# A change to a kernel

A Trainium2 kernel in raw Bass. Each change is traced through the code before it is run; then its result is given, and at the end why.

## The inputs

From the reference program:

~~~python
kernel_name = 'mk_adj_ffn_d1_adj_r2_58db5b'
~~~

The reference program's inputs, by name, type and shape:

~~~text
x: float32 [16, 512, 256]
adj: float32 [16, 512, 512]
L0_gnn_W1: float32 [512, 256]
L0_gnn_b1: float32 [512]
L0_gnn_gamma: float32 [512]
L0_gnn_beta: float32 [512]
L0_gnn_W2: float32 [256, 512]
L0_gnn_b2: float32 [256]
L0_ffn_router_w: float32 [256, 4]
L0_ffn_router_b: float32 [4]
L0_ffn_expert_w: float32 [4, 256, 256]
L0_ffn_expert_b: float32 [4, 256]
L0_ffn_out_w: float32 [256, 256]
L0_ffn_out_b: float32 [256]
L0_ffn_norm_w: float32 [256]
~~~

## The kernel

This version passes the check below. Parts that the changes do not touch are left out, as marked.

~~~python
from contextlib import ExitStack
import concourse.bass as bass
from concourse import mybir
ALU = mybir.AluOpType
ACT = mybir.ActivationFunctionType
F32 = mybir.dt.float32
F16 = mybir.dt.float16
BF16 = mybir.dt.bfloat16
I32 = mybir.dt.int32
X = mybir.AxisListType.X
RMAX = bass.bass_isa.ReduceOp.max
P = 128
# ... lines 13 to 15 left out
A2S = 2.0 ** -9
# ... lines 17 to 19 left out
def build(nc, x, adj, wrow, w1t, b1, gamma, beta, w2t, b2, rw, rb, ew, eb, ow, ob, nw, out):
    N, C, D = x.shape
    DH = w1t.shape[1]
    NE = ew.shape[1]
    CT, KD, KH = C // P, D // P, DH // P
    CG = 2
    assert (C, D, DH, NE) == (512, 256, 512, 4)
    with ExitStack() as ctx:
        def sb(name, shape, dt):
            return ctx.enter_context(nc.sbuf_tensor(name, shape, dt))
# ... lines 30 to 37 stand in the diff
        w2g = sb("w2g", [P, KH, D], F32)
        ewf = sb("ewf", [P, KD, NE * D], F32)
        owf = sb("owf", [P, KD, D], F32)
        rwf = sb("rwf", [P, KD, NE], F32)
        w1h, w1l = sb("w1h", [P, KD, DH], F16), sb("w1l", [P, KD, DH], F16)
        w2h, w2l = sb("w2h", [P, KH, D], F16), sb("w2l", [P, KH, D], F16)
        ewh, ewl = sb("ewh", [P, KD, NE * D], F16), sb("ewl", [P, KD, NE * D], F16)
        owh, owl = sb("owh", [P, KD, D], F16), sb("owl", [P, KD, D], F16)
# ... lines 46 to 53 stand in the diff
        brow = sb("brow", [1, NE * D], F32)
        bwrow = sb("bwrow", [1, D], F32)
        ebias = sb("ebias", [P, NE * D], BF16)
# ... lines 57 to 64 left out
        ksc = sb("ksc", [P, 8], F32)
# ... lines 66 to 70 left out
        tri = sb("tri", [P, CT, NE, NE], F32)
# ... lines 72 to 74 left out
        xin = sb("xin", [P, CT, D], F32)
        adjin = sb("adjin", [P, CT, C], F32)
        h16 = sb("h16", [P, CT, C], F16)
        ht16 = sb("ht16", [P, CT, C], F16)
        wcur = sb("wcur", [P, CT, 3], BF16)
        xbn = sb("xbn", [P, CT, 6], F32)
        xmv = sb("xmv", [P, CT, 2], F32)
# ... lines 82 to 87 stand in the diff
        a1h, a1l = sb("a1h", [P, CT, D], F16), sb("a1l", [P, CT, D], F16)
        a2h, a2l = sb("a2h", [P, KD, C], F16), sb("a2l", [P, KD, C], F16)
# ... lines 90 to 96 left out
        vh, vl = sb("vh", [P, CT, D], F16), sb("vl", [P, CT, D], F16)
        uh, ul = sb("uh", [P, CT, D], F16), sb("ul", [P, CT, D], F16)
        x1 = sb("x1", [P, CT, D], F32)
        ybn = sb("ybn", [P, CT, 6], F32)
        ymv = sb("ymv", [P, CT, 2], F32)
        yve, yrs, ynm, ynb = (sb(n, [P, CT], F32) for n in ("yve", "yrs", "ynm", "ynb"))
        x1k = sb("x1k", [P, CT, D], F32)
        x2 = sb("x2", [P, CT, D], F32)
        x2o = sb("x2o", [P, CT, D], F32)
        xth, xtl = sb("xth", [P, KD, C], F16), sb("xtl", [P, KD, C], F16)
        spare = sb("spare", [P, 1], F32)
        lg = sb("lg", [P, CT, NE], F32)
        ldf, tie, beat = (sb(n, [P, CT, NE, NE], F32) for n in ("ldf", "tie", "beat"))
        rank, lsel, arg, th, wt, mask = (sb(n, [P, CT, NE], F32) for n in ("rank", "lsel", "arg", "th", "wt", "mask"))
        lsum = sb("lsum", [P, CT], F32)
        silu = sb("silu", [P, 4, 512], F32)
        comb = sb("comb", [P, CT, D], F32)
# ... lines 114 to 119 left out
        w_in, c_pool, c_dve, c_act, c_pe = (sem(n) for n in ("w_in", "c_pool", "c_dve", "c_act", "c_pe"))
        x_in, adj_in, out_st = sem("x_in"), sem("adj_in"), sem("out_st")
        ht_rdy, a3_rdy, hnt_rdy = sem("ht_rdy"), sem("a3_rdy"), sem("hnt_rdy")
        a1_rdy, a2_rdy, v_rdy, u_rdy, b3_rdy = (sem(n) for n in ("a1_rdy", "a2_rdy", "v_rdy", "u_rdy", "b3_rdy"))
        xt_rdy, ct_rdy, o_rdy = sem("xt_rdy"), sem("ct_rdy"), sem("o_rdy")
        d_rdy, lg_rdy = sem("d_rdy"), sem("lg_rdy")
        e_rdy = sem("e_rdy")
        ht_cp, a1_hi, relu_dn, hn_dn, hnt_hi, u_hi, x2_dn, sq_dn, xn_dn = (
            sem(n) for n in ("ht_cp", "a1_hi", "relu_dn", "hn_dn", "hnt_hi", "u_hi", "x2_dn", "sq_dn", "xn_dn"))
        a2_hi, v_hi, xt_hi, ct_hi = (sem(n) for n in ("a2_hi", "v_hi", "xt_hi", "ct_hi"))
        xs_hi, th_dn = sem("xs_hi"), sem("th_dn")
        silu_dn = sem("silu_dn")
        h_made, be_max, be_dn, xs_lo, xstat, lg_dn, arg_dn, mask_dn = (
            sem(n) for n in ("h_made", "be_max", "be_dn", "xs_lo", "xstat", "lg_dn", "arg_dn", "mask_dn"))
        d_step = sem("d_step")
        r_step = sem("r_step")
        a1_lo, z_dn, hbn_dn, hstat, hnt_lo, u_lo, x1_dn, ybn_dn, xbn_dn, yf_dn = (
            sem(n) for n in ("a1_lo", "z_dn", "hbn_dn", "hstat", "hnt_lo", "u_lo", "x1_dn", "ybn_dn", "xbn_dn", "yf_dn"))
        ystat = sem("ystat")
        a2_lo, v_lo, xt_lo, ct_lo, y_dn = (sem(n) for n in ("a2_lo", "v_lo", "xt_lo", "ct_lo", "y_dn"))
        comb_st = sem("comb_st")
# ... lines 141 to 147 stand in the diff
            body(eng, 0, True, False, True)
            with eng.Fori(1, N - 1) as g:
# ... lines 150 to 153 left out
        NWEIGHTS = 14
        @block.sync
        def _(sp):
            sp.dma_start(xin[:, :, :], x[0].rearrange("(t p) d -> p t d", p=P)).then_inc(x_in, 16)
            sp.dma_start(adjin[:, :, :], adj[0].rearrange("(t p) e -> p t e", p=P)).then_inc(adj_in, 16)
            for dst, src in (
# ... lines 160 to 162 left out
                (ewf[:, :, :].rearrange("p k (e h) -> p k e h", e=NE), ew.rearrange("(k p) e h -> p k e h", p=P)),
                (owf[:, :, :], ow.rearrange("(k p) h -> p k h", p=P)),
# ... lines 165 to 180 stand in the diff
                        sp.wait_ge(out_rdy, 2 * f + j + 1)
                        sp.dma_start(out[f].rearrange("(t p) d -> p t d", p=P)[:, CG * j:CG * j + CG, :],
                                     outb[:, CG * j:CG * j + CG, :]).then_inc(out_st, 16)
            steps(sp, body, None)
            sp.wait_ge(out_st, 32 * N)
        @block.gpsimd
        def _(gp):
            tt = nc.gpsimd.tensor_tensor
# ... lines 189 to 199 left out
            def root(stat, mv, ve, rs, nm, nb, sem_st, g, per, k, s, stat_per, stat_k):
                gp.wait_ge(stat, stat_per * g + stat_k)
                tt(ve[:, s], mv[:, s, 1], epsln[:, s], ALU.add).then_inc(sem_st, 1)
                tt(nm[:, s], mv[:, s, 0], mone[:, s], ALU.mult).then_inc(sem_st, 1)
                gp.wait_ge(sem_st, per * g + k + 2)
                tt(rs[:, s], ve[:, s], mhalf[:, s], ALU.pow).then_inc(sem_st, 1)
                gp.wait_ge(sem_st, per * g + k + 3)
                tt(nb[:, s], nm[:, s], rs[:, s], ALU.mult).then_inc(sem_st, 1)
            ALL = slice(0, CT)
            def prep_x(g, again=True):
                if again:
# ... lines 211 to 238 stand in the diff
                if ffn:
                    gp.wait_ge(sq_dn, 4 * f + 4)
                    tt(yms[:, :], yss[:, :], invd[:, :], ALU.mult).then_inc(rr_st, 1)
                    gp.wait_ge(rr_st, 3 * f + 1)
                    tt(yme[:, :], yms[:, :], epsrms[:, :], ALU.add).then_inc(rr_st, 1)
# ... lines 244 to 250 stand in the diff
                        gp.wait_ge(yf_dn, 4 * f + CG * j + CG)
                        tt(outb[:, s, :], yf[:, s, :], x1k[:, s, :], ALU.add).then_inc(out_rdy, 1)
                if prep:
                    make_xb(g + 1)
                if ffn:
                    gp.wait_ge(out_st, 32 * f + 32)
            steps(gp, body, None)
# ... lines 258 to 278 stand in the diff
            def hi_rows(dst, src, t, scale, s_hi):
                af(dst, src, ACT.Copy, scale=scale).then_inc(s_hi, 1)
            def expert(act, f, i):
                act.wait_ge(e_rdy, 8 * f + i + 1)
                if i >= 4:
                    act.wait_ge(comb_st, 16 * f + 4 * ((i - 4) // 2) + 4)
                af(silu[:, i % 4, :], bank[E_BANK[i]][:, :], ACT.Silu, scale=ksc[:, 2:3]).then_inc(silu_dn, 1)
# ... lines 286 to 295 left out
            def v_part(act, g, j):
                act.wait_ge(v_rdy, 2 * g + j + 1)
                af(vh[:, CG * j:CG * j + CG, :], bank[V_BANK[j]][:, :].rearrange("p (t d) -> p t d", t=CG),
                   ACT.Copy, scale=VS).then_inc(v_hi, 1)
            def ct_part(act, f, j):
                act.wait_ge(ct_rdy, 2 * f + j + 1)
                af(cth[:, :, 256 * j:256 * j + 256], bank[CT_BANK[j]][:, :].rearrange("p (k c) -> p k c", k=KD),
                   ACT.Copy).then_inc(ct_hi, 1)
            def squares(act, f, j):
                act.wait_ge(y_dn, 2 * f + j + 1)
                for t in range(CG * j, CG * j + CG):
# ... lines 307 to 312 stand in the diff
                    if ffn:
                        act.wait_ge(be_max, g)
                    for k in range(CT):
                        act.wait_ge(ht_rdy, 4 * g + k + 1)
# ... lines 317 to 333 stand in the diff
                        af(xth[:, :, 256 * j:256 * j + 256],
                           bank[XT_BANK[j]][:, :].rearrange("p (k c) -> p k c", k=KD),
                           ACT.Copy, scale=XS).then_inc(xt_hi, 1)
                if conv:
# ... lines 338 to 371 stand in the diff
                if ffn:
                    ct_part(act, f, 0)
                if conv:
                    v_part(act, g, 1)
                if ffn:
                    ct_part(act, f, 1)
                    squares(act, f, 0)
                if conv:
# ... lines 380 to 386 stand in the diff
            steps(act, body, None)
        @block.vector
        def _(dve):
            v = nc.vector
            TT, TS, STT = v.tensor_tensor, v.tensor_scalar, v.scalar_tensor_tensor
            own = sem("dve_setup")
            count = [0]
            def done(ins):
# ... lines 395 to 400 stand in the diff
                    dve.wait_ge(u_rdy, 2 * g)
                TS(h16[:, :, :], adjin[:, :, :], 0.0, None, ALU.not_equal).then_inc(h_made, 1)
            def prep_x_stats(g):
                dve.wait_ge(x_in, 16 * g + 16)
                for t in range(CT):
                    v.bn_stats(xbn[:, t, :], xin[:, t, :]).then_inc(xbn_dn, 1)
# ... lines 407 to 414 left out
            def prep_x_lo(g):
                dve.wait_ge(xs_hi, g + 1)
                STT(xsl[:, :, :], xn[:, :, :], XS, xsh[:, :, :], ALU.mult, ALU.subtract).then_inc(xs_lo, 1)
            prep_h(0, again=False)
            prep_x_stats(0)
            prep_x_aggr(0, again=False)
            done(v.memset(mags[:, :], 0.0))
            done(v.memset(ones[:, :], 1.0))
            done(v.memset(ebias[:, :], 0.0))
            done(v.memset(vbias[:, :], 0.0))
# ... lines 425 to 433 stand in the diff
                if scale != 1.0:
                    done(TS(mags[0:rows, col:col + 1], mags[0:rows, col:col + 1], scale, None, ALU.mult))
            magnitude(0, w1f[:, :, :].rearrange("p k n -> p (k n)"), P, KD * DH, 1.0)
            magnitude(1, w2g[:, :, :].rearrange("p k n -> p (k n)"), P, KH * D, 1.0)
            magnitude(2, ewf[:, :, :].rearrange("p k n -> p (k n)"), P, KD * NE * D, 1.0)
# ... lines 439 to 473 left out
            for i, (full, hi, lo) in enumerate(((w1f, w1h, w1l), (w2g, w2h, w2l), (ewf, ewh, ewl),
                                                (owf, owh, owl), (rwf, rwh, rwl))):
                ins = STT(lo[:, :, :], full[:, :, :], wsc[:, i:i + 1], hi[:, :, :], ALU.mult, ALU.subtract)
                if i < 4:
# ... lines 478 to 494 stand in the diff
            def h_stats(g, t):
                dve.wait_ge(relu_dn, 4 * g + t + 1)
                v.bn_stats(hbn[:, t, :], r[:, t, :]).then_inc(hbn_dn, 1)
            def h_aggr(g, t):
                v.bn_aggr(hmv[:, t, :], hbn[:, t, :]).then_inc(hstat, 1)
            def hnt_part(g, t):
                dve.wait_ge(hnt_hi, 4 * g + t + 1)
                STT(hntl[:, t, :], bank[HNT_BANK[t]][:, :], HS, hnth[:, t, :], ALU.mult, ALU.subtract).then_inc(hnt_lo, 1)
# ... lines 503 to 507 left out
            def ct_part(f, j):
                dve.wait_ge(ct_hi, 2 * f + j + 1)
                s = slice(256 * j, 256 * j + 256)
                TT(ctl[:, :, s], bank[CT_BANK[j]][:, :].rearrange("p (k c) -> p k c", k=KD), cth[:, :, s],
                   ALU.subtract).then_inc(ct_lo, 1)
            def y_part(f, j):
                dve.wait_ge(o_rdy, 2 * f + j + 1)
                if j == 0:
                    dve.wait_ge(x2o_dn, f + 1)
# ... lines 517 to 522 stand in the diff
                    dve.wait_ge(ht_cp, 4 * g + 4)
# ... lines 524 to 546 stand in the diff
                        s = slice(256 * j, 256 * j + 256)
# ... lines 548 to 624 stand in the diff
                    ct_part(f, 1)
                    y_part(f, 0)
                if conv:
# ... lines 628 to 667 stand in the diff
            mm = nc.tensor.matmul
            def three(outp, lh, ll, rh, rl, first, last):
                mm(outp, lh, rh, start=first, stop=False)
                mm(outp, lh, rl, start=False, stop=False)
                return mm(outp, ll, rh, start=False, stop=last)
            pe.wait_ge(w_in, 16 * NWEIGHTS)
            for k in range(KH):
                ins = mm(bank[0][0:1, 0:D], bet[:, k:k + 1], w2f[:, k, :], start=(k == 0), stop=(k == KH - 1))
            ins.then_inc(c_pe, 1)
            def experts(f, t):
                for p in range(2):
                    i = 2 * t + p
                    b = bank[E_BANK[i]][:, :]
                    if i == 2:
                        pe.wait_ge(lg_dn, f + 1)
                    if i >= 3:
                        pe.wait_ge(silu_dn, 8 * f + i - 2)
                    mm(b, ones[:, :], ebias[:, 512 * p:512 * p + 512], start=True, stop=False)
                    for k in range(KD):
                        ins = three(b, xth[:, k, P * t:P * t + P], xtl[:, k, P * t:P * t + P],
                                    ewh[:, k, 512 * p:512 * p + 512], ewl[:, k, 512 * p:512 * p + 512], False, k == KD - 1)
                    ins.then_inc(e_rdy, 1)
# ... lines 690 to 707 left out
            def transposed_comb(f, j):
# ... lines 709 to 711 left out
                for k in range(KD):
                    for t in range(CG):
                        ins = nc.tensor.transpose(bank[CT_BANK[j]][:, 256 * k + P * t:256 * k + P * t + P],
                                                  comb[:, CG * j + t, P * k:P * k + P], ident[:, :])
                ins.then_inc(ct_rdy, 1)
            def out_product(f, j):
                pe.wait_ge(ct_lo, 2 * f + j + 1)
                for t in range(CG * j, CG * j + CG):
                    b = bank[O_BANK[j]][:, D * (t % CG):D * (t % CG) + D]
                    for k in range(KD):
# ... lines 722 to 735 stand in the diff
                    pe.wait_ge(h_made, g + 1)
                    for k in range(CT):
                        if ffn:
# ... lines 739 to 747 stand in the diff
                            ins = nc.tensor.transpose(bank[HT_BANK[k]][:, 0:256].bitcast(F16)[:, P * c:P * c + P],
# ... lines 749 to 756 stand in the diff
                        pe.wait_ge(x1_dn, 4 * g)
                    for t in range(CT):
                        for k in range(CT):
                            ins = mm(bank[D_BANK][:, 4 * t:4 * t + 3], ht16[:, k, P * t:P * t + P], wcur[:, k, :],
                                     start=(k == 0), stop=(k == CT - 1))
                    ins.then_inc(d_rdy, 1)
                if ffn:
                    for j in range(2):
                        pe.wait_ge(x2_dn, 4 * f + CG * j + CG)
                        for k in range(KD):
                            for t in range(CG):
                                ins = nc.tensor.transpose(bank[XT_BANK[j]][:, 256 * k + P * t:256 * k + P * t + P],
# ... lines 769 to 781 stand in the diff
                        for k in range(KD):
                            ins = three(bank[R_BANK][:, NE * t:NE * t + NE], xth[:, k, P * t:P * t + P],
                                        xtl[:, k, P * t:P * t + P], rwh[:, k, :], rwl[:, k, :], k == 0, k == KD - 1)
                    ins.then_inc(lg_rdy, 1)
                    experts(f, 0)
                if conv:
                    pe.wait_ge(a2_lo, 2 * g + 2)
                    for t in range(CT):
                        for k in range(KD):
                            ins = three(bank[A3_BANK[t]][:, :], a2h[:, k, P * t:P * t + P], a2l[:, k, P * t:P * t + P],
# ... lines 792 to 802 stand in the diff
                    transposed_h(g, 3)
                    v_tile(g, 2)
                if ffn:
                    transposed_comb(f, 0)
                if conv:
                    v_tile(g, 3)
                if ffn:
# ... lines 810 to 822 stand in the diff
def kernel(x, adj, L0_gnn_W1, L0_gnn_b1, L0_gnn_gamma, L0_gnn_beta, L0_gnn_W2, L0_gnn_b2, L0_ffn_router_w,
           L0_ffn_router_b, L0_ffn_expert_w, L0_ffn_expert_b, L0_ffn_out_w, L0_ffn_out_b, L0_ffn_norm_w):
# ... lines 825 to 857 left out
~~~

## The check

Each version is built for the chip and then run in the instruction-level simulator with its race detector on. The run must end, and the outputs must be finite and agree with the reference within bounds. A version can fail by a data race, a semaphore race, a deadlock, NaN or inf, wrong values, a read of memory that it has not written, or a refusal by the build. The simulator fills memory that was never written with NaN and refuses most reads of bytes that still belong to an earlier tile. The race detector takes semaphore waits and drains, with what follows from them, as order. Queue order serves between TensorE's matmuls and transposes, except in the row-tile case below; on another engine it does not order a compute instruction's write after an earlier compute instruction's read, whatever the distance. It also counts as data races, when nothing orders them, two engines on one PSUM bank and 32-partition quadrant, reads included; two matmuls from different row tiles of one tiling mode into one bank and quadrant; and two Pool instructions in which different Q7 cores both read or both write the same 16 partitions, the cores being counted from each operand's start partition. A wait on an engine's compute instruction covers its earlier compute instructions. Most reads of SBUF or PSUM bytes last written under another tensor's name are refused, padding included.

## Change 1, to the kernel above

~~~diff
--- before.py
+++ after.py
@@ -30,8 +30,8 @@
         def sem(name):
             return ctx.enter_context(nc.semaphore(name))
         bank = [ctx.enter_context(nc.psum_tensor(f"bank{i}", [P, 512], F32)) for i in range(8)]
-        HT_BANK, A1_BANK, D_BANK, A2_BANK = (0, 2, 3, 1), (0, 2), 4, (3, 1)
-        A3_BANK, HNT_BANK, V_BANK, U_BANK, B3_BANK = (0, 2, 3, 1), (4, 0, 4, 0), (1, 2), (3, 4), (1, 4)
+        HT_BANK, A1_BANK, D_BANK, A2_BANK = (0, 3, 4, 1), (0, 3), 2, (4, 1)
+        A3_BANK, HNT_BANK, V_BANK, U_BANK, B3_BANK = (0, 3, 4, 1), (2, 0, 2, 0), (1, 2), (3, 4), (1, 2)
         XT_BANK, R_BANK, E_BANK, CT_BANK, O_BANK = (5, 6), 7, (5, 6, 7, 5, 6, 7, 5, 6), (7, 5), (6, 7)
         w1f = sb("w1f", [P, KD, DH], F32)
         w2f = sb("w2f", [P, KH, D], F32)
@@ -46,8 +46,7 @@
         rwh, rwl = sb("rwh", [P, KD, NE], F16), sb("rwl", [P, KD, NE], F16)
         gam, bet = sb("gam", [P, KH], F32), sb("bet", [P, KH], F32)
         b1b = sb("b1b", [P, DH], F32)
-        b2b = sb("b2b", [P, CT, D], F32)
-        obb = sb("obb", [P, CT, D], F32)
+        b2b, obb = sb("b2b", [P, D], F32), sb("obb", [P, D], F32)
         nwb = sb("nwb", [P, D], F32)
         rbb = sb("rbb", [P, CT, NE], F32)
         ebrow = sb("ebrow", [1, NE * D], F32)
@@ -82,6 +81,7 @@
         xve, xrs, xnm, xnb = (sb(n, [P, CT], F32) for n in ("xve", "xrs", "xnm", "xnb"))
         xn = sb("xn", [P, CT, D], F32)
         xsh, xsl = sb("xsh", [P, CT, D], F16), sb("xsl", [P, CT, D], F16)
+        xsum = sb("xsum", [P, CT, D], F32)
         xb = sb("xb", [P, CT, D], F32)
         deg, dmax, be = (sb(n, [P, CT], F32) for n in ("deg", "dmax", "be"))
         dsum, dclip, drec, dn, dna, dnb = (sb(n, [P, CT], F32) for n in ("dsum", "dclip", "drec", "dn", "dna", "dnb"))
@@ -141,7 +141,7 @@
         xrs_st, yrs_st = sem("xrs_st"), sem("yrs_st")
         hrs_st = sem("hrs_st")
         rr_st = sem("rr_st")
-        xb_st = sem("xb_st")
+        xs_sum, xb_dn = sem("xs_sum"), sem("xb_dn")
         w_cur, x1_kept, x2o_dn = sem("w_cur"), sem("x1_kept"), sem("x2o_dn")
         out_rdy = sem("out_rdy")
         def steps(eng, body, prep):
@@ -165,16 +165,16 @@
                 (rwf[:, :, :], rw.rearrange("(k p) e -> p k e", p=P)),
                 (ebrow[:, :], eb), (wf[:, :, :], wrow),
                 (b1b[:, :], b1.to_broadcast([P, DH])),
-                (b2b[:, 0, :], b2.to_broadcast([P, D])), (obb[:, 0, :], ob.to_broadcast([P, D])),
+                (b2b[:, :], b2.to_broadcast([P, D])), (obb[:, :], ob.to_broadcast([P, D])),
                 (nwb[:, :], nw.to_broadcast([P, D])), (rbb[:, 0, :], rb.to_broadcast([P, NE])),
             ):
                 sp.dma_start(dst, src).then_inc(w_in, 16)
             def body(sp, g, conv, ffn, prep):
                 if prep:
+                    sp.wait_ge(xs_sum, g + 1)
+                    sp.dma_start(xin[:, :, :], x[g + 1].rearrange("(t p) d -> p t d", p=P)).then_inc(x_in, 16)
                     sp.wait_ge(h_made, g + 1)
                     sp.dma_start(adjin[:, :, :], adj[g + 1].rearrange("(t p) e -> p t e", p=P)).then_inc(adj_in, 16)
-                    sp.wait_ge(xb_st, 2 * g + 2)
-                    sp.dma_start(xin[:, :, :], x[g + 1].rearrange("(t p) d -> p t d", p=P)).then_inc(x_in, 16)
                 if ffn:
                     f = g - 1
                     for j in range(2):
@@ -211,28 +211,32 @@
                     gp.wait_ge(d_rdy, g)
                 root(xstat, xmv, xve, xrs, xnm, xnb, xrs_st, g, 4, 0, ALL, 1, 1)
                 nc.gpsimd.tensor_copy(wcur[:, :, :], wparts[:, g, :, :]).then_inc(w_cur, 1)
-            def make_xb(g, again=True):
+            def sum_x(g, again=True):
                 gp.wait_ge(xn_dn, 4 * g + 4)
                 if again:
+                    gp.wait_ge(xb_dn, g)
+                tt(xsum[:, :, :], xin[:, :, :], xn[:, :, :], ALU.add).then_inc(xs_sum, 1)
+            def make_xb(g, again=True):
+                if again:
                     gp.wait_ge(x1_dn, 4 * g)
-                tt(xb[:, :, :], xin[:, :, :], xn[:, :, :], ALU.add).then_inc(xb_st, 1)
-                gp.wait_ge(xb_st, 2 * g + 1)
-                tt(xb[:, :, :], xb[:, :, :], b2b[:, :, :], ALU.add).then_inc(xb_st, 1)
+                gp.wait_ge(xs_sum, g + 1)
+                tt(xb[:, :, :], xsum[:, :, :], b2b[:, :].unsqueeze(1).to_broadcast([P, CT, D]), ALU.add).then_inc(xb_dn, 1)
             gp.wait_ge(c_dve, 1)
             nc.gpsimd.partition_all_reduce(pmax[:, :], mags[:, :], P, RMAX).then_inc(c_pool, 1)
+            gp.wait_ge(w_in, 16 * NWEIGHTS)
             gp.wait_ge(c_dve, 2)
             prep_x(0, again=False)
+            sum_x(0, again=False)
             make_xb(0, again=False)
             def body(gp, g, conv, ffn, prep):
                 f = g - 1
-                if ffn:
-                    gp.wait_ge(x2_dn, 4 * f + 4)
-                    if not prep:
-                        gp.wait_ge(out_rdy, 2 * f)
-                    tt(x2o[:, :, :], x2[:, :, :], obb[:, :, :], ALU.add).then_inc(x2o_dn, 1)
-                    nc.gpsimd.tensor_copy(x1k[:, :, :], x1[:, :, :]).then_inc(x1_kept, 1)
                 if prep:
                     prep_x(g + 1)
+                if ffn:
+                    gp.wait_ge(x2_dn, 4 * f + 4)
+                    tt(x2o[:, :, :], x2[:, :, :], obb[:, :].unsqueeze(1).to_broadcast([P, CT, D]), ALU.add).then_inc(x2o_dn, 1)
+                if prep:
+                    sum_x(g + 1)
                 if conv:
                     for t in range(CT):
                         root(hstat, hmv, hve, hrs, hnm, hnb, hrs_st, g, 16, 4 * t, slice(t, t + 1), 4, t + 1)
@@ -244,7 +248,8 @@
                     gp.wait_ge(rr_st, 3 * f + 2)
                     tt(yrr[:, :], yme[:, :], mhalf[:, :], ALU.pow).then_inc(rr_st, 1)
                 if conv:
-                    root(ystat, ymv, yve, yrs, ynm, ynb, yrs_st, g, 4, 0, ALL, 1, 1)
+                    for j in range(2):
+                        root(ystat, ymv, yve, yrs, ynm, ynb, yrs_st, g, 8, 4 * j, slice(CG * j, CG * j + CG), 2, j + 1)
                 if ffn:
                     for j in range(2):
                         s = slice(CG * j, CG * j + CG)
@@ -258,21 +263,24 @@
         @block.scalar
         def _(act):
             af = nc.scalar.activation
-            def prep_x(g, again=True):
-                act.wait_ge(xrs_st, 4 * g + 4)
-                if again:
-                    act.wait_ge(xb_st, 2 * g)
-                    act.wait_ge(xs_lo, g)
-                for t in range(CT):
+            def prep_x(g, tiles, again=True):
+                if tiles[0] == 0:
+                    act.wait_ge(xrs_st, 4 * g + 4)
+                    if again:
+                        act.wait_ge(xs_sum, g)
+                        act.wait_ge(xs_lo, g)
+                for t in tiles:
                     af(xn[:, t, :], xin[:, t, :], ACT.Identity, bias=xnb[:, t:t + 1],
                        scale=xrs[:, t:t + 1]).then_inc(xn_dn, 1)
+            def prep_x_hi(g, again=True):
                 act.wait_ge(xn_dn, 4 * g + 4)
                 if again:
                     act.wait_ge(a1_rdy, 2 * g)
                 af(xsh[:, :, :], xn[:, :, :], ACT.Copy, scale=XS).then_inc(xs_hi, 1)
             act.wait_ge(c_pool, 8)
             af(ysq[:, 0:1], epsln[:, 0:1], ACT.Silu).then_inc(c_act, 1)
-            prep_x(0, again=False)
+            prep_x(0, range(CT), again=False)
+            prep_x_hi(0, again=False)
             act.wait_ge(c_dve, 3)
             for i, (full, hi) in enumerate(((w1f, w1h), (w2g, w2h), (ewf, ewh), (owf, owh), (rwf, rwh))):
                 af(hi[:, :, :], full[:, :, :], ACT.Copy, scale=wsc[:, i:i + 1]).then_inc(c_act, 1)
@@ -307,6 +315,16 @@
                     if t > 0:
                         act.wait_ge(sq_dn, 4 * f + t)
                     af(ysq[:, :], y[:, t, :], ACT.Square, accum_out=yss[:, t:t + 1]).then_inc(sq_dn, 1)
+            def a1_part(act, g, j):
+                act.wait_ge(a1_rdy, 2 * g + j + 1)
+                for e in range(CG * j, CG * j + CG):
+                    af(a1h[:, e, :], bank[A1_BANK[j]][:, D * (e % CG):D * (e % CG) + D], ACT.Copy,
+                       scale=be[:, e:e + 1]).then_inc(a1_hi, 1)
+            def x2_part(act, f, j):
+                act.wait_ge(yrs_st, 8 * f + 4 * j + 4)
+                for t in range(CG * j, CG * j + CG):
+                    af(x2[:, t, :], x1[:, t, :], ACT.Identity, bias=ynb[:, t:t + 1],
+                       scale=yrs[:, t:t + 1]).then_inc(x2_dn, 1)
             def body(act, g, conv, ffn, prep):
                 f = g - 1
                 if conv:
@@ -317,17 +335,14 @@
                         af(ht16[:, k, :], bank[HT_BANK[k]][:, 0:256].bitcast(F16), ACT.Copy,
                            accum_out=deg[:, k:k + 1]).then_inc(ht_cp, 1)
                 if ffn:
-                    act.wait_ge(yrs_st, 4 * f + 4)
-                    for t in range(CT):
-                        af(x2[:, t, :], x1[:, t, :], ACT.Identity, bias=ynb[:, t:t + 1],
-                           scale=yrs[:, t:t + 1]).then_inc(x2_dn, 1)
+                    x2_part(act, f, 0)
                 if conv:
                     act.wait_ge(be_dn, g + 1)
-                    for e in range(CT):
-                        if e % CG == 0:
-                            act.wait_ge(a1_rdy, 2 * g + e // CG + 1)
-                        af(a1h[:, e, :], bank[A1_BANK[e // CG]][:, 256 * (e % CG):256 * (e % CG) + 256], ACT.Copy,
-                           scale=be[:, e:e + 1]).then_inc(a1_hi, 1)
+                    a1_part(act, g, 0)
+                if ffn:
+                    x2_part(act, f, 1)
+                if conv:
+                    a1_part(act, g, 1)
                 if ffn:
                     for j in range(2):
                         act.wait_ge(xt_rdy, 2 * f + j + 1)
@@ -338,34 +353,42 @@
                     for k in range(KD):
                         act.wait_ge(a2_rdy, 2 * g + k + 1)
                         af(a2h[:, k, :], bank[A2_BANK[k]][:, :], ACT.Copy, scale=A2S).then_inc(a2_hi, 1)
-                if ffn:
+                if prep:
+                    prep_x(g + 1, range(CT))
+                if ffn:
+                    expert(act, f, 0)
                     act.wait_ge(arg_dn, f + 1)
                     af(th[:, :, :], arg[:, :, :], ACT.Tanh).then_inc(th_dn, 1)
-                    expert(act, f, 0)
                     expert(act, f, 1)
                 if prep:
-                    prep_x(g + 1)
+                    prep_x_hi(g + 1)
                 if conv:
                     relu(act, g, 0)
                     relu(act, g, 1)
                     relu(act, g, 2)
                     norm_h(act, g, 0)
                     relu(act, g, 3)
+                if ffn:
+                    expert(act, f, 2)
+                if conv:
                     norm_h(act, g, 1)
                 if ffn:
-                    expert(act, f, 2)
+                    expert(act, f, 3)
                 if conv:
                     norm_h(act, g, 2)
                 if ffn:
-                    expert(act, f, 3)
+                    expert(act, f, 4)
                 if conv:
                     norm_h(act, g, 3)
                 if ffn:
-                    for i in range(4, 8):
-                        expert(act, f, i)
+                    expert(act, f, 5)
                 if conv:
                     hnt_part(act, g, 0)
                     hnt_part(act, g, 1)
+                if ffn:
+                    expert(act, f, 6)
+                    expert(act, f, 7)
+                if conv:
                     hnt_part(act, g, 2)
                     v_part(act, g, 0)
                     hnt_part(act, g, 3)
@@ -380,7 +403,7 @@
                     for e in range(CT):
                         if e % CG == 0:
                             act.wait_ge(u_rdy, 2 * g + e // CG + 1)
-                        af(uh[:, e, :], bank[U_BANK[e // CG]][:, 256 * (e % CG):256 * (e % CG) + 256], ACT.Copy,
+                        af(uh[:, e, :], bank[U_BANK[e // CG]][:, D * (e % CG):D * (e % CG) + D], ACT.Copy,
                            scale=be[:, e:e + 1]).then_inc(u_hi, 1)
                 if ffn:
                     squares(act, f, 1)
@@ -395,6 +418,8 @@
                 count[0] += 1
                 ins.then_inc(own, 1)
                 dve.wait_ge(own, count[0])
+            def flat(t):
+                return t[:, :, :, :].rearrange("p t e j -> p (t e j)")
             def prep_h(g, again=True):
                 dve.wait_ge(adj_in, 16 * g + 16)
                 if again:
@@ -425,9 +450,8 @@
             dve.wait_ge(w_in, 16 * NWEIGHTS)
             for k in range(KH):
                 done(TS(w2g[:, k, :], w2f[:, k, :], gam[:, k:k + 1], None, ALU.mult))
-            for dst in (b2b, obb, rbb):
-                for t in range(1, CT):
-                    done(v.tensor_copy(dst[:, t, :], dst[:, 0, :]))
+            for t in range(1, CT):
+                done(v.tensor_copy(rbb[:, t, :], rbb[:, 0, :]))
             def magnitude(col, src, rows, n, scale):
                 done(STT(absbuf[0:rows, 0:n], src, -1.0, src, ALU.mult, ALU.max))
                 done(v.reduce_max(mags[0:rows, col:col + 1], absbuf[0:rows, 0:n], X))
@@ -478,17 +502,16 @@
                     done(ins)
             ins.then_inc(c_dve, 1)
             prep_x_lo(0)
-            def combine(f, t):
-                for e in range(NE):
-                    src = silu[:, (2 * t + e // 2) % 4, D * (e % 2):D * (e % 2) + D]
-                    m = mask[:, t, e:e + 1]
-                    if e % 2 == 0:
-                        dve.wait_ge(silu_dn, 8 * f + 2 * t + e // 2 + 1)
-                    if e == 0:
-                        TS(comb[:, t, :], src, m, None, ALU.mult).then_inc(comb_st, 1)
-                    else:
-                        dve.wait_ge(comb_st, 16 * f + 4 * t + e)
-                        STT(comb[:, t, :], src, m, comb[:, t, :], ALU.mult, ALU.add).then_inc(comb_st, 1)
+            def combine(f, t, e):
+                src = silu[:, (2 * t + e // 2) % 4, D * (e % 2):D * (e % 2) + D]
+                m = mask[:, t, e:e + 1]
+                if e % 2 == 0:
+                    dve.wait_ge(silu_dn, 8 * f + 2 * t + e // 2 + 1)
+                if e == 0:
+                    TS(comb[:, t, :], src, m, None, ALU.mult).then_inc(comb_st, 1)
+                else:
+                    dve.wait_ge(comb_st, 16 * f + 4 * t + e)
+                    STT(comb[:, t, :], src, m, comb[:, t, :], ALU.mult, ALU.add).then_inc(comb_st, 1)
             def z_part(g, t):
                 dve.wait_ge(a3_rdy, 4 * g + t + 1)
                 STT(z[:, t, :], bank[A3_BANK[t]][:, :], dna[:, t:t + 1], b1b[:, :], ALU.mult, ALU.add).then_inc(z_dn, 1)
@@ -517,6 +540,50 @@
                 s = slice(CG * j, CG * j + CG)
                 STT(y[:, s, :], bank[O_BANK[j]][:, :].rearrange("p (t d) -> p t d", t=CG), ksc[:, 3:4], x2o[:, s, :],
                     ALU.mult, ALU.add).then_inc(y_dn, 1)
+            def a1_part(g, j):
+                dve.wait_ge(a1_hi, 4 * g + CG * j + CG)
+                for e in range(CG * j, CG * j + CG):
+                    STT(a1l[:, e, :], bank[A1_BANK[j]][:, D * (e % CG):D * (e % CG) + D], be[:, e:e + 1], a1h[:, e, :],
+                        ALU.mult, ALU.subtract).then_inc(a1_lo, 1)
+            def d_vector(g):
+                dve.wait_ge(d_rdy, g + 1)
+                v.reduce_sum(dsum[:, :], bank[D_BANK][:, 0:CT * 4].rearrange("p (t w) -> p t w", w=4)[:, :, 0:3],
+                             X).then_inc(d_step, 1)
+                dve.wait_ge(d_step, 6 * g + 1)
+                TS(dclip[:, :], dsum[:, :], 1.2e-38, None, ALU.max).then_inc(d_step, 1)
+                dve.wait_ge(d_step, 6 * g + 2)
+                v.reciprocal(drec[:, :], dclip[:, :]).then_inc(d_step, 1)
+                dve.wait_ge(d_step, 6 * g + 3)
+                STT(dn[:, :], dsum[:, :], 0.0, drec[:, :], ALU.is_gt, ALU.mult).then_inc(d_step, 1)
+                dve.wait_ge(d_step, 6 * g + 4)
+                TS(dna[:, :], dn[:, :], ksc[:, 0:1], None, ALU.mult).then_inc(d_step, 1)
+                TS(dnb[:, :], dn[:, :], ksc[:, 1:2], None, ALU.mult).then_inc(d_step, 1)
+            def route(f):
+                dve.wait_ge(lg_rdy, f + 1)
+                STT(lg[:, :, :], bank[R_BANK][:, 0:CT * NE].rearrange("p (t e) -> p t e", e=NE), ksc[:, 4:5],
+                    rbb[:, :, :], ALU.mult, ALU.add).then_inc(lg_dn, 1)
+                dve.wait_ge(lg_dn, f + 1)
+                TT(ldf[:, :, :, :], lg[:, :, :].unsqueeze(2).to_broadcast([P, CT, NE, NE]),
+                   lg[:, :, :].unsqueeze(3).to_broadcast([P, CT, NE, NE]), ALU.subtract).then_inc(r_step, 1)
+                dve.wait_ge(r_step, 8 * f + 1)
+                STT(flat(tie), flat(ldf), 0.0, flat(tri), ALU.is_ge, ALU.mult).then_inc(r_step, 1)
+                dve.wait_ge(r_step, 8 * f + 2)
+                STT(flat(beat), flat(ldf), 0.0, flat(tie), ALU.is_gt, ALU.max).then_inc(r_step, 1)
+                dve.wait_ge(r_step, 8 * f + 3)
+                v.reduce_sum(rank[:, :, :], beat[:, :, :, :], X).then_inc(r_step, 1)
+                dve.wait_ge(r_step, 8 * f + 4)
+                STT(lsel[:, :, :], rank[:, :, :], 1.5, lg[:, :, :], ALU.is_lt, ALU.mult).then_inc(r_step, 1)
+                dve.wait_ge(r_step, 8 * f + 5)
+                v.reduce_sum(lsum[:, :], lsel[:, :, :], X).then_inc(r_step, 1)
+                dve.wait_ge(r_step, 8 * f + 6)
+                STT(arg[:, :, :], lsum[:, :].unsqueeze(2).to_broadcast([P, CT, NE]), -0.5, lg[:, :, :],
+                    ALU.mult, ALU.add).then_inc(arg_dn, 1)
+            def make_mask(f):
+                dve.wait_ge(th_dn, f + 1)
+                TS(wt[:, :, :], th[:, :, :], ksc[:, 5:6], ksc[:, 6:7], ALU.mult, ALU.add).then_inc(r_step, 1)
+                dve.wait_ge(r_step, 8 * f + 7)
+                STT(mask[:, :, :], rank[:, :, :], 1.5, wt[:, :, :], ALU.is_lt, ALU.mult).then_inc(r_step, 1)
+                dve.wait_ge(r_step, 8 * f + 8)
             def body(dve, g, conv, ffn, prep):
                 f = g - 1
                 if conv:
@@ -524,23 +591,9 @@
                     TS(dmax[:, :], deg[:, :], 1.0, None, ALU.max).then_inc(be_max, 1)
                     dve.wait_ge(be_max, g + 1)
                     v.reciprocal(be[:, :], dmax[:, :]).then_inc(be_dn, 1)
-                    for e in range(CT):
-                        if e % CG == 0:
-                            dve.wait_ge(a1_hi, 4 * g + e + CG)
-                        STT(a1l[:, e, :], bank[A1_BANK[e // CG]][:, 256 * (e % CG):256 * (e % CG) + 256],
-                            be[:, e:e + 1], a1h[:, e, :], ALU.mult, ALU.subtract).then_inc(a1_lo, 1)
-                    dve.wait_ge(d_rdy, g + 1)
-                    v.reduce_sum(dsum[:, :], bank[D_BANK][:, 0:CT * 4].rearrange("p (t w) -> p t w", w=4)[:, :, 0:3],
-                                 X).then_inc(d_step, 1)
-                    dve.wait_ge(d_step, 6 * g + 1)
-                    TS(dclip[:, :], dsum[:, :], 1.2e-38, None, ALU.max).then_inc(d_step, 1)
-                    dve.wait_ge(d_step, 6 * g + 2)
-                    v.reciprocal(drec[:, :], dclip[:, :]).then_inc(d_step, 1)
-                    dve.wait_ge(d_step, 6 * g + 3)
-                    STT(dn[:, :], dsum[:, :], 0.0, drec[:, :], ALU.is_gt, ALU.mult).then_inc(d_step, 1)
-                    dve.wait_ge(d_step, 6 * g + 4)
-                    TS(dna[:, :], dn[:, :], ksc[:, 0:1], None, ALU.mult).then_inc(d_step, 1)
-                    TS(dnb[:, :], dn[:, :], ksc[:, 1:2], None, ALU.mult).then_inc(d_step, 1)
+                    a1_part(g, 0)
+                if conv:
+                    a1_part(g, 1)
                 if ffn:
                     for j in range(2):
                         dve.wait_ge(xt_hi, 2 * f + j + 1)
@@ -548,77 +601,80 @@
                         STT(xtl[:, :, s], bank[XT_BANK[j]][:, :].rearrange("p (k c) -> p k c", k=KD), XS,
                             xth[:, :, s], ALU.mult, ALU.subtract).then_inc(xt_lo, 1)
                 if conv:
-                    for k in range(KD):
-                        dve.wait_ge(a2_hi, 2 * g + k + 1)
-                        STT(a2l[:, k, :], bank[A2_BANK[k]][:, :], A2S, a2h[:, k, :], ALU.mult,
-                            ALU.subtract).then_inc(a2_lo, 1)
+                    d_vector(g)
                 if prep:
                     prep_x_stats(g + 1)
-                if ffn:
-                    dve.wait_ge(lg_rdy, f + 1)
-                    STT(lg[:, :, :], bank[R_BANK][:, 0:CT * NE].rearrange("p (t e) -> p t e", e=NE), ksc[:, 4:5],
-                        rbb[:, :, :], ALU.mult, ALU.add).then_inc(lg_dn, 1)
-                    dve.wait_ge(lg_dn, f + 1)
-                    TT(ldf[:, :, :, :], lg[:, :, :].unsqueeze(2).to_broadcast([P, CT, NE, NE]),
-                       lg[:, :, :].unsqueeze(3).to_broadcast([P, CT, NE, NE]), ALU.subtract).then_inc(r_step, 1)
+                if conv:
+                    dve.wait_ge(a2_hi, 2 * g + 1)
+                    STT(a2l[:, 0, :], bank[A2_BANK[0]][:, :], A2S, a2h[:, 0, :], ALU.mult,
+                        ALU.subtract).then_inc(a2_lo, 1)
                 if prep:
                     prep_x_aggr(g + 1)
-                if ffn:
-                    flat = (lambda t: t[:, :, :, :].rearrange("p t e j -> p (t e j)"))
-                    dve.wait_ge(r_step, 8 * f + 1)
-                    STT(flat(tie), flat(ldf), 0.0, flat(tri), ALU.is_ge, ALU.mult).then_inc(r_step, 1)
-                    dve.wait_ge(r_step, 8 * f + 2)
-                    STT(flat(beat), flat(ldf), 0.0, flat(tie), ALU.is_gt, ALU.max).then_inc(r_step, 1)
-                    dve.wait_ge(r_step, 8 * f + 3)
-                    v.reduce_sum(rank[:, :, :], beat[:, :, :, :], X).then_inc(r_step, 1)
-                    dve.wait_ge(r_step, 8 * f + 4)
-                    STT(lsel[:, :, :], rank[:, :, :], 1.5, lg[:, :, :], ALU.is_lt, ALU.mult).then_inc(r_step, 1)
-                    dve.wait_ge(r_step, 8 * f + 5)
-                    v.reduce_sum(lsum[:, :], lsel[:, :, :], X).then_inc(r_step, 1)
-                    dve.wait_ge(r_step, 8 * f + 6)
-                    STT(arg[:, :, :], lsum[:, :].unsqueeze(2).to_broadcast([P, CT, NE]), -0.5, lg[:, :, :],
-                        ALU.mult, ALU.add).then_inc(arg_dn, 1)
-                    dve.wait_ge(th_dn, f + 1)
-                    TS(wt[:, :, :], th[:, :, :], ksc[:, 5:6], ksc[:, 6:7], ALU.mult, ALU.add).then_inc(r_step, 1)
-                    dve.wait_ge(r_step, 8 * f + 7)
-                    STT(mask[:, :, :], rank[:, :, :], 1.5, wt[:, :, :], ALU.is_lt, ALU.mult).then_inc(r_step, 1)
-                    dve.wait_ge(r_step, 8 * f + 8)
-                    combine(f, 0)
-                if prep:
-                    prep_x_lo(g + 1)
+                if conv:
+                    dve.wait_ge(a2_hi, 2 * g + 2)
+                    STT(a2l[:, 1, :], bank[A2_BANK[1]][:, :], A2S, a2h[:, 1, :], ALU.mult,
+                        ALU.subtract).then_inc(a2_lo, 1)
+                if ffn:
+                    route(f)
+                    make_mask(f)
+                    combine(f, 0, 0)
+                    combine(f, 0, 1)
                 if conv:
                     dve.wait_ge(d_step, 6 * g + 6)
                     z_part(g, 0)
+                if ffn:
+                    combine(f, 0, 2)
+                if conv:
                     z_part(g, 1)
+                if ffn:
+                    combine(f, 0, 3)
+                if conv:
                     h_stats(g, 0)
+                    dve.wait_ge(hbn_dn, 4 * g + 1)
                     z_part(g, 2)
+                    h_aggr(g, 0)
                     h_stats(g, 1)
-                    dve.wait_ge(hbn_dn, 4 * g + 1)
+                    dve.wait_ge(hbn_dn, 4 * g + 2)
                     z_part(g, 3)
-                    h_aggr(g, 0)
-                    dve.wait_ge(hbn_dn, 4 * g + 2)
+                    h_aggr(g, 1)
                     h_stats(g, 2)
-                    h_aggr(g, 1)
+                if ffn:
+                    combine(f, 1, 0)
+                    combine(f, 1, 1)
+                if conv:
                     dve.wait_ge(hbn_dn, 4 * g + 3)
                     h_stats(g, 3)
                     h_aggr(g, 2)
                     dve.wait_ge(hbn_dn, 4 * g + 4)
-                    v.memset(spare[:, :], 0.0)
-                if ffn:
-                    combine(f, 1)
-                if conv:
+                    if ffn:
+                        combine(f, 1, 2)
+                    else:
+                        v.memset(spare[:, :], 0.0)
                     h_aggr(g, 3)
                 if ffn:
-                    combine(f, 2)
-                    combine(f, 3)
+                    combine(f, 1, 3)
+                    combine(f, 2, 0)
+                    combine(f, 2, 1)
+                    combine(f, 2, 2)
+                    combine(f, 2, 3)
                 if conv:
                     hnt_part(g, 0)
+                if ffn:
+                    combine(f, 3, 0)
+                    combine(f, 3, 1)
+                if conv:
                     hnt_part(g, 1)
+                if ffn:
+                    combine(f, 3, 2)
+                    combine(f, 3, 3)
+                if conv:
                     hnt_part(g, 2)
                     v_part(g, 0)
                     hnt_part(g, 3)
                 if ffn:
                     ct_part(f, 0)
+                if prep:
+                    prep_x_lo(g + 1)
                 if conv:
                     v_part(g, 1)
                 if ffn:
@@ -628,40 +684,36 @@
                     for e in range(CT):
                         if e % CG == 0:
                             dve.wait_ge(u_hi, 4 * g + e + CG)
-                        STT(ul[:, e, :], bank[U_BANK[e // CG]][:, 256 * (e % CG):256 * (e % CG) + 256],
+                        STT(ul[:, e, :], bank[U_BANK[e // CG]][:, D * (e % CG):D * (e % CG) + D],
                             be[:, e:e + 1], uh[:, e, :], ALU.mult, ALU.subtract).then_inc(u_lo, 1)
                 if ffn:
                     y_part(f, 1)
+                    if not prep:
+                        dve.wait_ge(out_rdy, 2 * f)
+                    v.tensor_copy(x1k[:, :, :], x1[:, :, :]).then_inc(x1_kept, 1)
                 if prep:
                     prep_h(g + 1)
                 if conv:
-                    dve.wait_ge(xb_st, 2 * g + 2)
+                    dve.wait_ge(xb_dn, g + 1)
                     if ffn:
                         dve.wait_ge(x1_kept, f + 1)
                     for j in range(2):
                         dve.wait_ge(b3_rdy, 2 * g + j + 1)
                         for t in range(CG * j, CG * j + CG):
-                            STT(x1[:, t, :], bank[B3_BANK[j]][:, 256 * (t % CG):256 * (t % CG) + 256],
+                            STT(x1[:, t, :], bank[B3_BANK[j]][:, D * (t % CG):D * (t % CG) + D],
                                 dnb[:, t:t + 1], xb[:, t, :], ALU.mult, ALU.add).then_inc(x1_dn, 1)
                         for t in range(CG * j, CG * j + CG):
                             dve.wait_ge(x1_dn, 4 * g + t + 1)
                             v.bn_stats(ybn[:, t, :], x1[:, t, :]).then_inc(ybn_dn, 1)
+                        dve.wait_ge(ybn_dn, 4 * g + CG * j + CG)
+                        v.memset(spare[:, :], 0.0)
+                        for t in range(CG * j, CG * j + CG):
+                            ins = v.bn_aggr(ymv[:, t, :], ybn[:, t, :])
+                        ins.then_inc(ystat, 1)
                 if ffn:
                     dve.wait_ge(rr_st, 3 * f + 3)
                     for t in range(CT):
-                        if t == 1 and conv:
-                            dve.wait_ge(ybn_dn, 4 * g + 4)
                         STT(yf[:, t, :], y[:, t, :], yrr[:, t:t + 1], nwb[:, :], ALU.mult, ALU.mult).then_inc(yf_dn, 1)
-                        if t == 1 and conv:
-                            for a in range(CT):
-                                ins = v.bn_aggr(ymv[:, a, :], ybn[:, a, :])
-                            ins.then_inc(ystat, 1)
-                elif conv:
-                    dve.wait_ge(ybn_dn, 4 * g + 4)
-                    v.memset(spare[:, :], 0.0)
-                    for a in range(CT):
-                        ins = v.bn_aggr(ymv[:, a, :], ybn[:, a, :])
-                    ins.then_inc(ystat, 1)
             steps(dve, body, None)
         @block.tensor
         def _(pe):
@@ -722,14 +774,21 @@
                         ins = three(b, cth[:, k, P * t:P * t + P], ctl[:, k, P * t:P * t + P], owh[:, k, :], owl[:, k, :],
                                     k == 0, k == KD - 1)
                 ins.then_inc(o_rdy, 1)
-            def incidence(g, banks, weights, hi, lo, s_rdy):
-                for e in range(CT):
+            def incidence(g, banks, weights, hi, lo, s_lo, per, s_rdy):
+                def part(e, ks):
                     b = bank[banks[e // CG]][:, D * (e % CG):D * (e % CG) + D]
-                    for k in range(CT):
+                    for k in ks:
                         mm(b, weights[:, k, P * e:P * e + P], hi[:, k, :], start=(k == 0), stop=False)
                         ins = mm(b, weights[:, k, P * e:P * e + P], lo[:, k, :], start=False, stop=(k == CT - 1))
-                    if e % CG == CG - 1:
-                        ins.then_inc(s_rdy, 1)
+                    return ins
+                pe.wait_ge(s_lo, per * g + per // 2)
+                part(0, (0, 1))
+                part(CG, (0, 1))
+                pe.wait_ge(s_lo, per * g + per)
+                part(0, (2, 3))
+                part(1, range(CT)).then_inc(s_rdy, 1)
+                part(CG, (2, 3))
+                part(CG + 1, range(CT)).then_inc(s_rdy, 1)
             def body(pe, g, conv, ffn, prep):
                 f = g - 1
                 if conv:
@@ -739,9 +798,9 @@
                             if k == 0:
                                 pe.wait_ge(hnt_lo, 4 * g)
                             elif k == 1:
-                                pe.wait_ge(v_lo, 2 * g)
+                                pe.wait_ge(u_lo, 4 * (g - 1) + 2)
                             elif k == 2:
-                                pe.wait_ge(u_lo, 4 * (g - 1) + 2)
+                                pe.wait_ge(u_lo, 4 * g)
                             else:
                                 pe.wait_ge(x1_dn, 4 * (g - 1) + 2)
                         for c in range(CT):
@@ -749,8 +808,15 @@
                                                       h16[:, c, P * k:P * k + P], ident16[:, :])
                         ins.then_inc(ht_rdy, 1)
                     pe.wait_ge(xs_lo, g + 1)
-                    pe.wait_ge(ht_cp, 4 * g + 2)
-                    incidence(g, A1_BANK, h16, xsh, xsl, a1_rdy)
+                    for e in range(CT):
+                        if e % CG == 0:
+                            pe.wait_ge(ht_cp, 4 * g + e // CG + 1)
+                        b = bank[A1_BANK[e // CG]][:, D * (e % CG):D * (e % CG) + D]
+                        for k in range(CT):
+                            mm(b, h16[:, k, P * e:P * e + P], xsh[:, k, :], start=(k == 0), stop=False)
+                            ins = mm(b, h16[:, k, P * e:P * e + P], xsl[:, k, :], start=False, stop=(k == CT - 1))
+                        if e % CG == CG - 1:
+                            ins.then_inc(a1_rdy, 1)
                     pe.wait_ge(ht_cp, 4 * g + 4)
                     pe.wait_ge(w_cur, g + 1)
                     if ffn:
@@ -769,13 +835,18 @@
                                                           x2[:, CG * j + t, P * k:P * k + P], ident[:, :])
                         ins.then_inc(xt_rdy, 1)
                 if conv:
-                    pe.wait_ge(a1_lo, 4 * g + 4)
-                    for d in range(KD):
-                        for k in range(CT):
-                            mm(bank[A2_BANK[d]][:, :], a1h[:, k, P * d:P * d + P], ht16[:, k, :], start=(k == 0), stop=False)
-                            ins = mm(bank[A2_BANK[d]][:, :], a1l[:, k, P * d:P * d + P], ht16[:, k, :], start=False,
-                                     stop=(k == CT - 1))
-                        ins.then_inc(a2_rdy, 1)
+                    for half in range(2):
+                        pe.wait_ge(a1_lo, 4 * g + CG * half + CG)
+                        for d in range(KD):
+                            if half == 0:
+                                pe.wait_ge(ht_cp, 4 * g + 3 + d)
+                            for k in range(CG * half, CG * half + CG):
+                                mm(bank[A2_BANK[d]][:, :], a1h[:, k, P * d:P * d + P], ht16[:, k, :],
+                                   start=(k == 0), stop=False)
+                                ins = mm(bank[A2_BANK[d]][:, :], a1l[:, k, P * d:P * d + P], ht16[:, k, :],
+                                         start=False, stop=(k == CT - 1))
+                            if half == 1:
+                                ins.then_inc(a2_rdy, 1)
                 if ffn:
                     pe.wait_ge(xt_lo, 2 * f + 2)
                     for t in range(CT):
@@ -792,11 +863,14 @@
                                         w1h[:, k, :], w1l[:, k, :], k == 0, k == KD - 1)
                         ins.then_inc(a3_rdy, 1)
                 if ffn:
-                    for t in range(1, CT):
-                        experts(f, t)
+                    experts(f, 1)
+                    experts(f, 2)
                 if conv:
                     transposed_h(g, 0)
                     transposed_h(g, 1)
+                if ffn:
+                    experts(f, 3)
+                if conv:
                     v_tile(g, 0)
                     transposed_h(g, 2)
                     v_tile(g, 1)
@@ -810,13 +884,11 @@
                     transposed_comb(f, 1)
                     out_product(f, 0)
                 if conv:
-                    pe.wait_ge(v_lo, 2 * g + 2)
-                    incidence(g, U_BANK, h16, vh, vl, u_rdy)
+                    incidence(g, U_BANK, h16, vh, vl, v_lo, 2, u_rdy)
                 if ffn:
                     out_product(f, 1)
                 if conv:
-                    pe.wait_ge(u_lo, 4 * g + 4)
-                    incidence(g, B3_BANK, ht16, uh, ul, b3_rdy)
+                    incidence(g, B3_BANK, ht16, uh, ul, u_lo, 4, b3_rdy)
             pe.wait_ge(c_pool, 11)
             pe.wait_ge(c_dve, 4)
             steps(pe, body, None)
~~~

### Trace

1. Hunks in order.
- Banks: HT/A3 become (0,3,4,1), A1 (0,3), D 2, A2 (4,1), HNT (2,0,2,0), B3 (1,2). V (1,2) and U (3,4) stay.
- `b2b`, `obb` shrink to [P, D]; `xsum` is new; `xb_st` becomes `xs_sum` and `xb_dn`.
- SP loads x[g+1] after `xs_sum`, ahead of adj.
- Pool: `sum_x`/`make_xb` split, `prep_x` first, `x1k` copy leaves, y root in two halves.
- ACT: `prep_x` split, `a1_part`/`x2_part` interleaved, experts spread.
- DVE: `combine` per e, `d_vector`, `route`, `make_mask`, later `prep_x_lo`, `x1k` copy, `ystat` twice per g.
- PE: `incidence` in halves, inline A1, A2 by halves, new HT waits, experts(3) later.

2. HT banks at g=1. k=0, bank 0: last used by HNT[3]; `hnt_lo >= 4` closes. k=1, bank 3: U[0]; `u_lo >= 2`. k=2, bank 4: U[1]; `u_lo >= 4`. k=3, bank 1: B3[0]; `x1_dn >= 2`. Each `u_lo` follows `u_hi`, so the ACT read is covered too.

3. A1: e=0 writes bank 0 after `ht_cp >= 4g+1`, and HT[0] is bank 0. e=2 writes bank 3 after `ht_cp >= 4g+2`, HT[1]. D in bank 2: its last user is B3[1], read under `x1_dn`; `pe.wait_ge(x1_dn, 4 * g)` covers all four. A2 (4,1) are HT[2], HT[3]; `ht_cp >= 4g+4` was already met before D.

4. A3 (0,3,4,1): banks 0,3 were A1, `a1_lo >= 4g+4` waited in half 1; banks 4,1 were A2, `a2_lo >= 2g+2`.

5. HNT[0] is now bank 2, the D bank. Is DVE's read of D finished? Transposing h needs the normalised h, hence `relu`, hence `z_dn`, and `z_part(g, 0)` stands behind `dve.wait_ge(d_step, 6 * g + 6)`. Ordered by data. V[1]=2 now follows HNT[2]=2: the waits of `v_tile` are left out, but tile 2 consumes `hntl[:, 2, :]`, whose writer is the very instruction that reads bank 2. V[0]=1 follows A3[3]; `z_part(g, 3)` precedes `hnt_part(g, 0)` on DVE, and a wait on the latter covers it. U (3,4) follows A3[1], A3[2], likewise. B3 (1,2) follows V (1,2); U's incidence waited for `v_lo >= 2g+2`.

6. Do the split accumulation groups clear each other's bits? `incidence` opens part 0 in one bank and part 2 in the other. The Trainium skill's PSUM page says a `first_mm` clears the written bits over the whole bank in the quadrants written. Part 1's start comes only after `part(0, (2, 3))`, and part 3's after `part(CG, (2, 3))`. Two groups are never open in one bank. A2's halves keep d=0 in bank 4 and d=1 in bank 1; D finished earlier in bank 2. Start is only at k=0 and stop at k=3. Sound.

7. Half waits: U, per=2: `v_lo` 2g+1 supplies tiles 0,1 (`vh` in CG pairs), 2g+2 the rest. B3, per=4: `u_lo` 4g+2, then 4g+4. A2 half 0: `a1_lo` 4g+2. The k ranges match. `u_rdy` and `b3_rdy` rise once per finished bank.

8. x chain. `sum_x(g)` waits `xn_dn >= 4g+4` and raises `xs_sum` to g+1; SP then overwrites xin. The xin readers (bn_stats, the xn activations, `sum_x`) all precede it through `xstat`, `xrs_st`, `xn_dn`. xn(g+1) waits `xs_sum >= g+1` and `xs_lo >= g+1`. xsum is rewritten after `xb_dn >= g+1`; xb after `x1_dn >= 4(g+1)`. DVE's read of xb waits `xb_dn >= g+1`. `xsl(g+1)` waits `xs_hi >= g+2`, behind which ACT waited `a1_rdy >= 2g+2`. `wcur(g+1)` waits `d_rdy >= g+1`.

9. Does root overwrite xrs/xnb under ACT, now that `prep_x(g+1)` is first? `sum_x(g)` on Pool had already waited `xn_dn >= 4g+4`. Held.

10. Pool reads b2b and obb directly: `gp.wait_ge(w_in, 16 * NWEIGHTS)` is new, with 14 loads counted (w1, w2, ew, ow, gamma, beta, rw, eb, wrow, b1, b2, ob, nw, rb). The operands are SBUF fp32 with a zero-step middle dim, and an AP of that kind already feeds `ldf`. SBUF: 6144 bytes saved, 4096 added.

11. `x1k` on DVE: is the Pool read for f-1 done? `y_part(f, 0)` waits `x2o_dn >= f+1`, which Pool issues after outb(f-1). RAW: Pool's outb waits `yf_dn`, later on DVE than the copy. x1's overwrite waits `x1_kept >= f+1`, and ACT's x2 reads lie behind `xt_hi`. In the last body, without conv, `yf_dn` still follows the copy. x2o is rewritten after Pool waited `yf_dn` of f-1.

12. y root: ystat waits 2g+1, 2g+2 meet two increments per g. yrs_st goes 8g+1..4, then 5..8; internal waits are k+2 and k+3; ACT waits 8f+4j+4. The columns of ymv and yrs are disjoint between halves. Rewriting them at g+1 follows Pool's `x2_dn >= 4f+4`. `ybn_dn` 4g+2, 4g+4 guard each aggregation; bn_stats of j=1 writes other columns. The two `spare` memsets are separated by the second `ybn_dn` wait.

13. `combine`: comb_st waits 16f+4t+e match the unchanged t-major order. silu slots: expert 4,5 wait 16f+4, expert 6,7 wait 16f+8. r_step counts 1..6 in `route`, 7 and 8 in `make_mask`; d_step 1..6.

14. Deadlock in a middle trip. DVE reaches a1, xt, D, x stats, a2 half 0, x aggr; Pool roots x; ACT's `prep_x` follows a2h, which needs only PE. Is PE held? `a2_rdy` needs a1_lo only. ACT expert 0 then tanh: route needs `lg_rdy`, issued before experts(0). DVE z0, z1, h_stats0, z2, aggr0, h_stats1, z3, aggr1, h_stats2; ACT relu0-2, norm0, relu3, expert2. `combine(1,0)` needs expert 2: reached. `combine(1,2)` needs expert 3, after norm_h 1, which needs aggr1: issued. aggr3 after it feeds norm_h 3, after expert 4 (comb_st 16f+4 reached).

15. PE experts(2), i=5 waits silu 3 (expert 2), met before norm_h 1. experts(3) wait silu 4 and 5, met before ACT's `hnt_part(0)`. DVE `combine(3,0)` needs expert 6, which stands after ACT `hnt_part(1)`; that needs PE's transposed_h 1, in bank 0 and independent of DVE's hnt 0 by bank. transposed_h's own waits are left out; DVE has already done hnt 0 there. Experts 6, 7 then need experts(3), issued before v_tile 0. No cycle.

16. Comb transposes use banks 7, 5 after experts; their waits are left out but must already hold in the last body, which has no conv work to order them. XT[1] in bank 6 at g+1 follows O[0], since x2 needs `ystat`, later than `y_part`. h16 is rewritten after `u_rdy >= 2g+2`.

17. Weighing: no fault was met. The riskiest access is HNT[0] in D's bank 2, closed by `dve.wait_ge(d_step, 6 * g + 6)` ahead of `z_part(g, 0)`; next is V[1] on HNT's bank, closed by the `hntl` dependency. The forecast is a pass, with the remaining risk in the lines left out.

Verdict before the run: it passes the check (chance of passing: 86 in 100).

### Result

The version deadlocked.

~~~text
DeadlockException: Deadlock detected!
simulate(): machine quiescent with 49 timeline(s) still parked — deadlock:
  core 0 I-118: parked on SemWait { wait: SyncWait { sync_type: semaphore, id: 174, ant_name: Some("out_rdy"), wait_mode: sem_ge_imm, wait_value: Some(31), wait_reg: None }, receive_overhead_ns: 0 }
  core 0 I-1612: parked on SemWait { wait: SyncWait { sync_type: semaphore, id: 164, ant_name: Some("comb_st"), wait_mode: sem_ge_imm, wait_value: Some(247), wait_reg: None }, receive_overhead_ns: 7 }
  core 0 I-2878: parked on SemWait { wait: SyncWait { sync_type: semaphore, id: 164, ant_name: Some("comb_st"), wait_mode: sem_ge_imm, wait_value: Some(248), wait_reg: None }, receive_overhead_ns: 29 }
[cut]
~~~

## Trying a fix

The excerpt, cut after three lines, shows `out_rdy` waiting for 31 (SP, `2 * f + j + 1` with f=15, j=0), `comb_st` for 247 (DVE, `16 * f + 4 * t + e` with t=1, e=3) and `comb_st` for 248 (ACT's expert 6). Trip f=15 is likely the final body, called with `conv` false. There the change's `combine(f, 1, 2)` is never issued, since its `if ffn:` lies inside `if conv:`. The count stops at 240+6=246, so `combine(f, 1, 3)` waits for 247 forever, ACT never reaches 248, and no output follows. A repair must supply this step once per ffn body, between e=1 and e=3. An `elif ffn:` on that block keeps the middle order, where the step also separates bn_stats from `h_aggr(g, 3)`. No other printed `combine` is nested so.

~~~diff
--- before.py
+++ after.py
@@ -652,4 +652,6 @@
                         v.memset(spare[:, :], 0.0)
                     h_aggr(g, 3)
+                elif ffn:
+                    combine(f, 1, 2)
                 if ffn:
                     combine(f, 1, 3)
~~~

The final body now issues all sixteen combines in order, so `comb_st` reaches 247 and 248 and expert 6 runs. Bodies with `conv` are unchanged, and no count or space total grows. The remaining risk is a second fault in the final body or in the left-out waits of `transposed_comb` and `v_tile`. Earlier trips ran past the new bank assignment without a reported race, which favours a pass. Chance of passing: 90 in 100.

The patched version passed the check.

The run confirms that the final body was short of one combine; it was not run on a chip. The patch cures the fault and gives up nothing. "ACT's expert 6" is a guess: `transposed_comb(f, 0)`, whose waits are left out, may wait for 248 too. "No count ... grows" is loose for the final body, whose combines now give 16 increments. Another place is the plain `if ffn:` block, with the memset kept under `conv`.

## Why change 1 failed

The deciding rule is in the code: the `comb_st` waits are absolute and assume 16 increments per f, so every body with `ffn` has to issue all sixteen combines. Before the change, `combine(f, 1)` stood as one call under a plain `if ffn:`, and the memset alone stood under `conv`. A chip would hang too (not run). The Trainium skill's page on debugging hangs names unsatisfiable semaphore waits as a usual cause.

The trace in hindsight. Step 13 was wrong: "comb_st waits 16f+4t+e match the unchanged t-major order." It checked the order of the calls but not the conditions around them. Step 14 tested for deadlock only "in a middle trip", where conv and ffn are both true, and for `combine(1,2)` checked only what it needs, not whether every body issues it. Steps 11 and 16 spoke of a last body without conv, yet no step ran the DVE combines through it.

The need for such a body shows in the printed code: with `f = g - 1` and `sp.wait_ge(out_st, 32 * N)`, a final ffn body past the last conv is required. The line that calls it is left out; the patch alters only bodies with `ffn` and without `conv`, so its pass shows that such a body runs. The `else` branch of the inner `if ffn:` serves only the first body, `body(eng, 0, True, False, True)`.

Step 14 also said that `a2_rdy` needs "a1_lo only". The code adds `pe.wait_ge(ht_cp, 4 * g + 3 + d)`; this does not alter the result.

To carry over. When a change interleaves the work of two pipeline stages under flags such as `conv` and `ffn`, count each semaphore's increments for every flag combination that runs, above all the last body, and where an instruction of one stage is nested under the other stage's flag, check that the remaining branch issues it too, as the `elif ffn:` of the patch does.
